# A change to a kernel

A Trainium2 kernel in raw Bass. Each change is traced through the code before it is run; then its result is given, and at the end why.

## The inputs

From the reference program:

~~~python
kernel_name = 'mk_conv_seq_d2_conv_nhwc512_r4_9a4b52'
~~~

The reference program's inputs, by name, type and shape:

~~~text
x: float32 [8, 56, 56, 128]
L0_conv_mlp_h1_w: float32 [896, 448]
L0_conv_mlp_w1_w: float32 [896, 448]
L0_conv_mlp_c_w: float32 [128, 128]
L0_conv_reweight_h_w: float32 [128, 128]
L0_conv_reweight_w_w: float32 [128, 128]
L0_conv_param_h: float32 [1, 448]
L0_conv_param_w: float32 [1, 448]
L1_conv_wq: float32 [128, 128]
L1_conv_bq: float32 [128]
L1_conv_wk: float32 [128, 128]
L1_conv_bk: float32 [128]
L1_conv_wv: float32 [128, 128]
L1_conv_bv: float32 [128]
L1_conv_wo: float32 [128, 128]
L1_conv_bo: float32 [128]
L1_conv_ln_gamma: float32 [128]
L1_conv_ln_beta: float32 [128]
L1_conv_spatial_bias: float32 [59, 59]
~~~

## The kernel

This version passes the check below. Parts that the changes do not touch are left out, as marked.

~~~python
from contextlib import ExitStack
import concourse.bass as bass
import numpy as np
from concourse import mybir
ALU = mybir.AluOpType
ACT = mybir.ActivationFunctionType
AX = mybir.AxisListType
F32 = mybir.dt.float32
F16 = mybir.dt.float16
I32 = mybir.dt.int32
B, H, W, C = 8, 56, 56, 128
GROUPS, S = 8, 16
DIM = H * S
HALF = DIM // 2
Q = HALF // 2
KT = 112
NK = HALF // KT
GP = 64
KR = GP + H
OT = DIM // 128
DIAG = 2 * W - 1
HEADS, DK = 8, 16
HG = 4
NG = HEADS // HG
TOK = H * W
NT = H // 2
QC = 8
CH = QC * W
NC = H // QC
UT = QC // 2
RP = 64
STK = 4 * DK
WIN = DIAG * W
STG_K = (H + QC - 1) * W
# ... lines 35 to 40 stand in the diff
LINKS = 11 + 4 * NEWTON
def constants():
    j = np.arange(Q)
    m = np.arange(HALF)[:, None]
    even = 2 * np.pi * ((2 * m * j) % DIM) / DIM
    odd = 2 * np.pi * (((2 * m + 1) * j) % DIM) / DIM
    e = np.concatenate([np.cos(even), -np.sin(even)], axis=1)
    o = np.concatenate([np.cos(odd), -np.sin(odd)], axis=1)
    e[:, Q] = 1.0 - 2.0 * (np.arange(HALF) % 2)
    o[:, Q] = 0.0
# ... lines 51 to 55 left out
    flags[:, 0] = -1.0 * (p % 32 >= DK)
    flags[:, 1] = -1.0 * (p % STK >= 2 * DK)
    flags[:, 2] = -1.0 * (p >= W)
    flags[:, 3] = 1.0 * (p != 0)
    ident = np.eye(128)
    fold = (p[:KT, None] % W == np.arange(W)[None, :]) * 1.0
    sums = (p[:, None] % 32 == DK) * (p[:, None] // 32 == p[None, :] // 32) * 1.0
    s = np.abs(np.arange(DIAG) - (W - 1))
# ... lines 64 to 69 left out
    return {"dft_even": f(e), "dft_odd": f(o), "inv_t": f(inv), "flags": f(flags), "ident": f(ident),
            "fold": f(fold), "sum_pick": f(sums), "dist_pick": f(pick), "flips": f(flips)}
def prepare_layer0(nc, a, w):
    with ExitStack() as ctx:
        sb = lambda n, s, d=F32: ctx.enter_context(nc.sbuf_tensor(n, s, d))
        sem = lambda n: ctx.enter_context(nc.semaphore(n))
# ... lines 76 to 79 left out
        ps = ctx.enter_context(nc.psum_tensor("prep_ps", [128, 8, 512], F32))
        loaded, cleared = sem("prep_loaded"), sem("prep_cleared")
        tr_ready, tr_copied = sem("prep_tr_ready"), sem("prep_tr_copied")
        g_ready, g_copied = sem("prep_g_ready"), sem("prep_g_copied")
        small_ready, small_copied = sem("prep_small_ready"), sem("prep_small_copied")
        block = ctx.enter_context(nc.Block())
        @block.sync
        def _(sp):
            sp.dma_start(w["ident"][:], a["ident"]).then_inc(loaded, 16)
# ... lines 89 to 95 left out
            for dst, src in (("dft_e", "dft_even"), ("dft_o", "dft_odd")):
                for e in range(2):
                    sp.dma_start(w[dst][GP * e:GP * e + H, :, :],
# ... lines 99 to 103 left out
        def _(pe):
            pe.wait_ge(loaded, 16 * 14)
            for i in range(3):
                last = nc.tensor.transpose(ps[:, 7, 128 * i:128 * i + 128], small[:, i, :], w["ident"][:])
            last.then_inc(small_ready, 1)
            n = 0
            for r in range(2):
                if r:
                    pe.wait_ge(g_copied, 2 * NK)
                for mt in range(NK):
                    for part in range(2):
# ... lines 115 to 117 left out
                        for t in tiles:
                            last = nc.tensor.transpose(ps[0:KT, n % 2, 128 * (t % 4):128 * (t % 4) + 128],
                                                       mlp[r][:, t, mt * KT:(mt + 1) * KT], w["ident"][:])
# ... lines 121 to 134 left out
        def _(act):
            act.wait_ge(small_ready, 1)
            nc.scalar.copy(w["chan_t"][:].rearrange("p i c -> p (i c)"), ps[:, 7, 0:384]).then_inc(small_copied, 1)
            for k in range(4 * NK):
                r, ct, hf = k // (2 * NK), k // 2 % NK, k % 2
                act.wait_ge(g_ready, k + 1)
                nc.scalar.copy(w["G"][r][:, ct, hf * HALF:(hf + 1) * HALF], ps[0:KT, 2 + k % 2, 0:HALF]).then_inc(g_copied, 1)
# ... lines 142 to 158 left out
def layer0(nc, a, w, scr):
    PARTS = 4
    PT = NT // PARTS
    with ExitStack() as ctx:
        sb = lambda n, s, d=F32: ctx.enter_context(nc.sbuf_tensor(n, s, d))
        sem = lambda n: ctx.enter_context(nc.semaphore(n))
# ... lines 165 to 178 left out
        ps = ctx.enter_context(nc.psum_tensor("l0_ps", [128, 8, 512], F32))
        TB, FB, IB = 0, 2, 6
        x_in, x_out = [sem(f"x{r}_in") for r in range(2)], sem("x_out")
        tr_ready = sem("tr_ready")
        zt_act, zt_dve = sem("zt_act"), sem("zt_dve")
        odd_ready, even_ready = sem("odd_ready"), sem("even_ready")
        odd_copied = sem("odd_copied")
        high_ready, squared, masked = sem("high_ready"), sem("squared"), sem("masked")
        y_ready = sem("y_ready")
        inv_ready = sem("inv_ready")
        added, mean_ready, mean_tr, mean_copied = sem("added"), sem("mean_ready"), sem("mean_tr"), sem("mean_copied")
        rew_ready, rew_copied, rew_out = sem("rew_ready"), sem("rew_copied"), sem("rew_out")
        mix_in, mix_out = [sem(f"mix_in{i}") for i in range(2)], sem("mix_out")
        xt_ready, xt_copied, chan_ready = sem("xt_ready"), sem("xt_copied"), sem("chan_ready")
        gap_clear = sem("gap_clear")
        passed = sem("passed")
        pool_step, dve_step, mixed = sem("pool_step"), sem("dve_step"), sem("mixed")
# ... lines 196 to 209 left out
        def _(sp):
            def load_image(b, r):
                sp.dma_start(x[r][:].rearrange("p (t c) -> p t c", c=C),
                             (a["x"] if r else xh)[bass.ds(b, 1)].rearrange("o p t c -> (o p) t c")).then_inc(x_in[r], 16)
# ... lines 214 to 218 left out
            def load_means(b, p):
                for rr in range(2):
                    sp.dma_start(ma[p % 2][rr * W:(rr + 1) * W, :],
                                 scr["rew"][bass.ds(b * 2, 1)].rearrange("o p c -> (o p) c")).then_inc(mix_in[p % 2], 16)
                    hv = scr["rew"][bass.ds(b * 2 + 1, 1)].rearrange("o (j r) c -> r o j c", r=2)[rr, :, p * PT:(p + 1) * PT, :]
                    sp.dma_start(mb[p % 2][rr * W:(rr + 1) * W, :, :], hv.broadcast_to([W, PT, C])).then_inc(mix_in[p % 2], 16)
            def store_branch(b, r):
                sp.wait_ge(added, HEAD + (b * 2 + r + 1) * NI * 2)
                sp.sem_inc(passed, 1)
# ... lines 228 to 230 left out
                sp.sem_inc(passed, 1)
            def store_means(b):
                for r in range(2):
                    sp.wait_ge(rew_copied, b * 2 + r + 1)
                    sp.sem_inc(passed, 1)
                    sp.dma_start(scr["rew"][bass.ds(b * 2 + r, 1)].rearrange("o p c -> (o p) c"), rew[:, r, :]).then_inc(rew_out, 16)
                sp.wait_ge(rew_out, (b * 2 + 2) * 16)
                sp.sem_inc(passed, 1)
                for p in range(2):
                    load_means(b, p)
            def store_mix(b, p):
                n = b * PARTS + p
                sp.wait_ge(mixed, HEAD + n + 1)
                sp.sem_inc(passed, 1)
# ... lines 245 to 248 left out
                sp.sem_inc(passed, 1)
# ... lines 250 to 252 left out
            def image(b, before, more):
# ... lines 254 to 256 left out
                else:
                    store_means(before)
                    sp.wait_ge(mean_ready, before * 2 + 2)
                    sp.sem_inc(passed, 1)
# ... lines 261 to 265 left out
                if more:
                    sp.wait_ge(mean_ready, b * 2 + 1)
                    sp.sem_inc(passed, 1)
# ... lines 269 to 281 left out
        def _(pool):
            def add_squares(b, r):
                for jt in range(2):
                    n = (b * 2 + r) * 2 + jt
                    pool.wait_ge(squared, n * 2 + 2)
                    nc.gpsimd.tensor_tensor(sq_re[:], sq_re[:], sq_im[:], ALU.add).then_inc(masked, 1)
            def mix(b, parts):
                for p in parts:
# ... lines 290 to 296 left out
                    nc.gpsimd.tensor_tensor(mh[i][:], mh[i][:], mw[i][:], ALU.add).then_inc(pool_step, 1)
                    nc.gpsimd.tensor_tensor(mb[i][:], mb[i][:], am, ALU.add).then_inc(pool_step, 1)
# ... lines 299 to 307 left out
        def _(pe):
            def transposes(b, r):
                pe.wait_ge(x_in[r], (b + 1) * 16)
                xv = x[r][:].rearrange("p (t c) -> p c t", c=C)
                for t in range(S):
                    pe.wait_ge(zt_dve if t % 2 else zt_act, HEAD + (b * 2 + r) * NT2 + t // 2)
                    pe.sem_inc(passed, 1)
                    for g in range(GROUPS):
                        last = nc.tensor.transpose(ps[0:H, TB + t % 2, g * W:(g + 1) * W], xv[:, g * S + t, :], w["ident"][0:H, 0:H])
# ... lines 317 to 344 left out
            def reweight(b):
                for r in range(2):
                    pe.wait_ge(mean_ready, b * 2 + r + 1)
                    pe.sem_inc(passed, 1)
                    nc.tensor.transpose(ps[:, TB + r, 0:H], mean[:, r, :], w["ident"][0:H, 0:H]).then_inc(mean_tr, 1)
# ... lines 350 to 361 left out
                        last = nc.tensor.transpose(ps[:, FB + t // 4, KT * (t % 4):KT * (t % 4) + KT], mx[p % 2][:, t, :], w["ident"][0:KT, 0:KT])
# ... lines 363 to 381 left out
            pe.sem_inc(mean_tr, 2)
# ... lines 383 to 388 left out
        def _(act):
            for head in (zt_act, odd_copied):
                act.sem_inc(head, HEAD)
            act.wait_ge(gap_clear, 2)
            def branch(b, r):
                for t in range(NT2):
                    act.wait_ge(tr_ready, (b * 2 + r) * S + 2 * t + 1)
                    e = GP * (t % 2)
                    nc.scalar.copy(zt[0][e:e + H, t // 2, :], ps[0:H, TB, 0:HALF]).then_inc(zt_act, 1)
# ... lines 398 to 408 left out
            def reweight(b):
                for r in range(2):
                    act.wait_ge(mean_tr, 2 + b * 2 + r + 1)
                    nc.scalar.activation(mean_t[:, r, :], ps[:, TB + r, 0:H], ACT.Copy, scale=1.0 / H).then_inc(mean_copied, 1)
                for r in range(2):
                    act.wait_ge(rew_ready, b * 2 + r + 1)
                    nc.scalar.copy(rew[:, r, :], ps[0:H, TB + r, 128:256]).then_inc(rew_copied, 1)
# ... lines 416 to 433 left out
        def _(dve):
            for head in (zt_dve, y_ready, added, mixed):
                dve.sem_inc(head, HEAD)
# ... lines 437 to 440 left out
            def average(b, r):
                dve.wait_ge(mean_tr, b * 2 + r + 1)
                dve.wait_ge(added, HEAD + (b * 2 + r + 1) * NI * 2)
                nc.vector.tensor_reduce(mean[:, r, :], x[r][:].rearrange("p (t c) -> p c t", c=C), AX.X, ALU.add).then_inc(mean_ready, 1)
            def mix(b, parts, start, steps):
                for p in parts:
# ... lines 447 to 455 left out
                    nc.vector.tensor_tensor(mh[i][:], mh[i][:], mw[i][:], ALU.add).then_inc(mixed, 1)
                return steps
            def image(b, before, more):
# ... lines 459 to 464 left out
                for r in range(2):
                    for t in range(NT2):
                        dve.wait_ge(tr_ready, (b * 2 + r) * S + 2 * t + 2)
                        e = GP * (t % 2)
                        nc.vector.tensor_copy(zt[1][e:e + H, t // 2, :], ps[0:H, TB + 1, 0:HALF]).then_inc(zt_dve, 1)
# ... lines 470 to 473 left out
                    for jt in range(2):
# ... lines 475 to 494 left out
                        for im, (lo, hi) in enumerate(((lo_re, hi_re), (lo_im, hi_im))):
                            yv = w["Y"][:, im * 2 + jt, :].rearrange("p (g e) -> p g e", e=GP)[:, :, 0:W]
                            nc.vector.tensor_tensor(yv, lo[:].rearrange("p (g e) -> p g e", e=W),
                                                    hi[:].rearrange("p (g e) -> p g e", e=W), ALU.add).then_inc(y_ready, 1)
                    xg = x[r][:].rearrange("p (t g s) -> p g t s", g=GROUPS, s=S)
                    for i in range(NI):
                        n = (b * 2 + r) * NI + i
                        dve.wait_ge(inv_ready, n + 1)
                        for odd in range(2):
                            g, t0 = (i // 2) * 2 + odd, (i % 2) * (H // 2)
                            dst = xg[:, g, t0:t0 + H // 2, :]
                            nc.vector.tensor_tensor(dst, ps[GP * odd:GP * odd + W, IB + i % 2, 0:HALF].rearrange("p (t s) -> p t s", s=S),
                                                    dst, ALU.add).then_inc(added, 1)
# ... lines 508 to 510 left out
            with dve.Fori(B - 1, B) as b:
                average(b, 1)
                mix(b, range(PARTS), (b + 1) * per_image - 2 * PARTS, 0)
def prepare_windows(nc, a, w, scr):
    with ExitStack() as ctx:
        sb = lambda n, s, d=F32: ctx.enter_context(nc.sbuf_tensor(n, s, d))
        sem = lambda n: ctx.enter_context(nc.semaphore(n))
        N = DIAG * DIAG
# ... lines 519 to 522 left out
        high = sb("high", [KT, 2, 512], F16)
        by_query = sb("by_query", [KT, DIAG - 1, RP], F16)
        ps = ctx.enter_context(nc.psum_tensor("win_ps", [128, 8, 512], F32))
        loaded, picked, copied, kept = sem("win_loaded"), sem("win_picked"), sem("win_copied"), sem("win_kept")
        spread, flipped, rounded, done = sem("win_spread"), sem("win_flipped"), sem("win_rounded"), sem("win_done")
        padded = sem("win_padded")
# ... lines 529 to 534 left out
        def _(sp):
# ... lines 536 to 539 left out
            sp.dma_start(scr["dist"].rearrange("s j -> (s j)").unsqueeze(0), line[:]).then_inc(kept, 16)
            sp.wait_ge(kept, 16)
            t = scr["dist"]
            sp.dma_start(mirrored[:].rearrange("p (s v) -> p s v", v=W),
                         bass.AP(t.tensor, t.offset, [[1, W], [DIAG, DIAG], [1, W]])).then_inc(spread, 16)
            sp.wait_ge(spread, 16)
            sp.wait_ge(done, 2 * len(cuts))
            sp.dma_start(scr["by_query"], by_query[:].rearrange("p s v -> p (s v)")).then_inc(kept, 16)
            sp.wait_ge(kept, 32)
        @block.gpsimd
        def _(pool):
            nc.gpsimd.memset(by_query[:], 0.0).then_inc(padded, 1)
# ... lines 552 to 578 left out
        def _(dve):
            dve.wait_ge(padded, 1)
            for n, (i, m) in enumerate(cuts):
                dve.wait_ge(rounded, n + 1)
                nc.vector.scalar_tensor_tensor(w["by_key"][:, i:i + m], high[:, n % 2, 0:m], w["flags"][0:KT, 2:3],
                                               ps[0:KT, n % 2, 0:m], ALU.mult, ALU.add).then_inc(done, 1)
                dve.wait_ge(flipped, 2 * n + 2)
                m = min(m, query - i)
                nc.vector.tensor_copy(by_query[:, i // W:(i + m) // W, 0:W],
                                      ps[0:KT, 2 + n % 2, 0:m].rearrange("p (s v) -> p s v", v=W)).then_inc(done, 1)
            dve.wait_ge(done, 2 * len(cuts))
def layer1(nc, a, w, scr, out):
    with ExitStack() as ctx:
        sb = lambda n, s, d=F32: ctx.enter_context(nc.sbuf_tensor(n, s, d))
        sem = lambda n: ctx.enter_context(nc.semaphore(n))
        VW = DK + 1
        xc = [sb(f"xc{i}", [KT, UT, C]) for i in range(2)]
        xT = sb("xT", [C, QC * RP])
        qs = sb("qs", [STK, HG, TOK], F16)
        ks = [sb(f"ks{g}", [STK + 1, HG, H * RP], F16) for g in range(NG)]
        v = [sb(f"v{g}", [GP + W, NT * HG * VW + 32 - VW]) for g in range(NG)]
# ... lines 600 to 607 stand in the diff
        wq4, wk4 = sb("wq4", [C, HEADS, STK]), sb("wk4", [C, HEADS, STK])
        wv, wo = sb("wv", [C, C]), sb("wo", [128, NG, C])
        bq4, bk4 = sb("bq4", [128, HG]), sb("bk4", [128, HG])
        bv = sb("bv", [GP + W, C])
        bo, gamma, beta = sb("bo", [KT, C]), sb("gamma", [KT, C]), sb("beta", [KT, C])
        fold16, id16 = sb("fold16", [KT, W], F16), sb("id16", [GP + W, KT], F16)
        sum_pick = sb("sum_pick", [128, 128])
        partial = sb("partial", [GP + W, UT * HG, NC])
        neg_max = sb("neg_max", [GP + W, UT * HG], F16)
        ctx_raw, recip, ctx1, ctx0c = sb("ctx_raw", [128, CH]), sb("recip", [128, CH]), sb("ctx1", [128, CH]), sb("ctx0c", [128, CH])
        ctx0 = sb("ctx0", [128, TOK])
        res_in, res = sb("res_in", [KT, UT, C]), sb("res", [KT, UT, C])
        stat = sb("stat", [KT, 3, UT])
        ps = ctx.enter_context(nc.psum_tensor("l1_ps", [128, 8, 512], F32))
        SB, CB, AB, MB = 0, 4, 5, 7
        loaded, set_up, clear = sem("l1_loaded"), sem("l1_set_up"), sem("clear")
        xc_in, xt_ready = [sem(f"xc{i}_in") for i in range(2)], sem("l1_xt_ready")
# ... lines 625 to 631 stand in the diff
        res_loaded, mixed_in, out_ready, stored, res_free = (sem("res_loaded"), sem("mixed_in"), sem("out_ready"),
                                                             sem("stored"), sem("res_free"))
        norm_step = sem("norm_step")
        passed = sem("l1_passed")
        block = ctx.enter_context(nc.Block())
# ... lines 637 to 643 stand in the diff
        K_LATE, K_NEXT = 4, 6
        K_ROWS = 52
        LAG = 2
        CLEARED = 6
        AHEAD = NC + 1
        C_PREP = NC - 2
        def ahead(k, g, c):
            first = 0 if not isinstance(c, int) else K_LATE if c == NC - 1 else K_NEXT if c == g == 0 else 0
            return max(0, min(MX, -(-MX * (k + 1 - first) // (K_ROWS - 3 - first))))
        rows = lambda t, n=RP: t.rearrange("p (h e) -> p h e", e=n)
        key_rows = lambda g: ks[g][:].rearrange("p h (s e) -> p (h s) e", e=RP)
        def number_sides(last):
            place = {}
            for g in range(NG):
                for c in range(NC):
                    final = last and g == NG - 1
                    if c or g:
                        place[g, c, "sum"] = len(place)
                        if g and c:
                            place[g, c, "mix"] = len(place)
                    for k in range(EX):
                        if k == K_ROWS and not (final and c == NC - 1):
                            place[g, c, "rows"] = len(place)
                        if c == C_PREP and K_PREP <= k < K_PREP + PREP and not final:
                            place[g, c, k - K_PREP] = len(place)
            place["end", "sum"] = len(place)
            place["end", "mix"] = len(place)
            return place
        FIRST = PREP + 1
        PLACES = {last: number_sides(last) for last in (False, True)}
        SIDES = len(PLACES[False])
        def side(b, last, g, c, what):
            place = PLACES[last]
            if g == "end":
                return FIRST + b * SIDES + place["end", what]
            if isinstance(c, int):
                return FIRST + b * SIDES + place[g, c, what]
            return FIRST + b * SIDES + place[g, 1, what] + (c - 1) * (place[g, 2, what] - place[g, 1, what])
        def images(eng, image):
            with eng.Fori(0, B - 1) as b:
                image(b, False)
            image(B - 1, True)
        def chunks(eng, g, last, step):
            final = last and g == NG - 1
            step(0, None if g == 0 else NC - 1, True, False)
            with eng.Fori(1, C_PREP) as c:
                step(c, c - 1, True, False)
            step(C_PREP, C_PREP - 1, True, not final)
            step(NC - 1, NC - 2, not final, False)
        @block.sync
        def _(sp):
            def load(dst, src):
                sp.dma_start(dst, src).then_inc(loaded, 16)
            sp.wait_ge(set_up, 1)
            load(ctx0c[0:KT, 0:W], a["fold"])
            for k in range(4):
                load(wq4[:, :, k * DK:(k + 1) * DK], a["L1_conv_wq"].rearrange("c (h d) -> c h d", d=DK))
                load(wk4[:, :, k * DK:(k + 1) * DK], a["L1_conv_wk"].rearrange("c (h d) -> c h d", d=DK))
            for dst, src in ((bq4, "L1_conv_bq"), (bk4, "L1_conv_bk")):
                for k in range(8):
                    sp.dma_start(dst[k * DK:(k + 1) * DK, :], a[src].rearrange("(m e d) -> e d m", e=2, d=DK)[k // 4],
                                 allow_slow_non_contiguous=True).then_inc(loaded, 16)
            load(wv[:], a["L1_conv_wv"])
            for g in range(NG):
                for j in range(HG):
                    h = g * HG + j
                    load(wo[32 * j:32 * j + DK, g, :], a["L1_conv_wo"][h * DK:(h + 1) * DK, :])
            for r in range(2):
                load(bv[r * GP:r * GP + W, :], a["L1_conv_bv"].partition_broadcast(W))
# ... lines 713 to 734 stand in the diff
                return t[bass.ds(b, 1), bass.ds(c * QC, QC)].rearrange("o (j r) w c -> r (o w) j c", r=2)[r]
            def load_chunk(b, ch):
                for r in range(2):
                    pool.dma_start(xc[ch % 2][r * W:(r + 1) * W, :, :], piece(scr["y"], b, ch, r)).then_inc(xc_in[ch % 2], 16)
            def project(b, G):
                load_chunk(b, 0)
                for ch in range(NC):
                    if ch + 1 < NC:
                        if ch:
                            pool.wait_ge(xt_ready, G * NC + ch)
                            pool.sem_inc(passed, 1)
                        load_chunk(b, ch + 1)
                    for i in range(4):
                        n = G * PJ + ch * 4 + i
                        m = (ch * 4 + i) % 3
                        pool.wait_ge(proj_full, n + 1)
                        pool.sem_inc(passed, 1)
                        nc.gpsimd.tensor_copy(half[m][:], full[m][:]).then_inc(proj_half, 1)
                pool.wait_ge(xt_ready, (G + 1) * NC)
                pool.sem_inc(passed, 1)
            def load_residual(b, c):
                pool.wait_ge(out_ready, HEAD + b * NC + c)
                pool.sem_inc(passed, 1)
                for r in range(2):
                    pool.dma_start(res_in[r * W:(r + 1) * W, :, :], piece(scr["y"], b, c, r)).then_inc(res_loaded, 16)
            def store(b, c):
                n = b * NC + c
                pool.wait_ge(out_ready, HEAD + n + 1)
                pool.sem_inc(passed, 1)
# ... lines 764 to 766 left out
                pool.sem_inc(res_free, 1)
            def outputs(b, first, end):
                with pool.Fori(first, end) as c:
                    load_residual(b, c)
                    store(b, c)
            nc.gpsimd.memset(key_rows(1)[STK:STK + 1, :, 0:W], 1.0).then_inc(clear, 1)
            pool.sem_inc(res_free, HEAD)
            with pool.Fori(0, 1) as b:
                project(b, b)
            def image(b, last):
                project(b, b * NG + 1)
                outputs(b, 0, C_PREP - 1)
                load_residual(b, C_PREP - 1)
                if not last:
                    project(b + 1, b * NG + 2)
                store(b, C_PREP - 1)
                outputs(b, C_PREP, NC)
            images(pool, image)
        @block.tensor
        def _(pe):
            def scores(g, k, between):
                t, pair = k // 2, k % 2
                for e in range(2):
                    j, bank = 2 * pair + e, SB + 2 * pair + e
                    for r, m in enumerate((GP, W)):
                        k0 = (2 * t + r) * RP
                        nc.tensor.matmul(ps[r * GP:r * GP + m, bank, 0:CH], ks[g][:, j, k0:k0 + m], q_exp[:, j, :],
                                         start=True, stop=True)
                    for r in range(2):
                        s0 = (H - 1 - 2 * t - r) * W
                        last = nc.tensor.matmul(ps[r * GP:r * GP + W, bank, 0:CH], fold16[:], win_exp[:, s0:s0 + CH],
                                                start=False, stop=True, skip_group_check=True)
                    if e == 0:
                        between()
                last.then_inc(exp_ready, 1)
            def weigh(g, k):
                t, pair = k // 2, k % 2
                for e in range(2):
                    j = 2 * pair + e
                    v0 = (t * HG + j) * VW
# ... lines 807 to 826 stand in the diff
                pe.wait_ge(side_free, HEAD + n)
                for j in range(HG):
                    for u in range(UT):
                        last = nc.tensor.matmul(ps[32 * j:32 * j + 1, MB, u * KT:(u + 1) * KT],
                                                neg_max[:, u * HG + j:u * HG + j + 1], id16[:], start=True, stop=True)
                last.then_inc(side_ready, 1)
            def project(G, g, t, n):
                ch, i = t // 6, t % 6
                pe.wait_ge(side_free, HEAD + n)
                if i == 0:
                    in_buffer = (NC + 1 - ch % 2) // 2
                    pe.wait_ge(xc_in[ch % 2], (G * in_buffer + ch // 2 + 1) * 32)
                    for u in range(UT):
                        last = nc.tensor.transpose(ps[:, MB, u * KT:(u + 1) * KT], xc[ch % 2][:, u, :], w["ident"][0:KT, 0:KT])
                    last.then_inc(side_ready, 1)
                elif i < 5:
                    h = g * HG + 2 * ((i - 1) // 2)
                    nc.tensor.matmul(ps[:, MB, 0:CH], (wk4 if i % 2 == 0 else wq4)[:, h:h + 2, :].rearrange("c h k -> c (h k)"),
                                     rows(xT[:])[:, :, 0:W], start=True, stop=True).then_inc(side_ready, 1)
                else:
                    for u in range(UT):
                        last = nc.tensor.matmul(ps[0:GP + W, MB, u * HG * DK:(u + 1) * HG * DK], xT[:, u * 2 * RP:u * 2 * RP + GP + W],
                                                wv[:, g * HG * DK:(g + 1) * HG * DK], start=True, stop=True)
                    last.then_inc(side_ready, 1)
            def spread_sums(n_chunk, n):
                pe.wait_ge(ctx_copied, n_chunk + 1)
                pe.wait_ge(side_free, HEAD + n)
                nc.tensor.matmul(ps[:, MB, 0:CH], sum_pick[:], ctx_raw[:], start=True, stop=True).then_inc(side_ready, 1)
            def mix(n_chunk, n):
                pe.wait_ge(ctx_ready, HEAD + n_chunk + 1)
                pe.wait_ge(side_free, HEAD + n)
                for u in range(UT):
                    for gg, cx in enumerate((ctx0c, ctx1)):
                        last = nc.tensor.matmul(ps[0:KT, MB, u * C:(u + 1) * C], cx[:, u * KT:(u + 1) * KT],
                                                wo[:, gg, :], start=gg == 0, stop=gg == 1)
                last.then_inc(side_ready, 1)
            pe.sem_inc(exp_ready, HEAD)
            pe.sem_inc(score_ready, AHEAD)
            pe.sem_inc(pv_done, 4)
            pe.wait_ge(set_up, 2)
            with pe.Fori(0, 1) as z:
                for t in range(PREP):
                    project(z, 0, t, z + t)
# ... lines 870 to 876 stand in the diff
                    G = b * NG + g
                    def step(c, before, maxima, projections):
                        n = G * NC + c
                        m = n + 1
                        for k in range(EX):
                            tiles = iter(range(ahead(k - 1, g, c), ahead(k, g, c)) if maxima else ())
                            def next_max():
                                i = next(tiles, None)
# ... lines 885 to 891 stand in the diff
                                next_max()
                                if before is not None:
                                    pe.wait_ge(exp_done, 2 + n * EX)
                                    for i in (EX - 2, EX - 1):
                                        weigh(g if not (isinstance(c, int) and c == 0) else 1 - g, i)
                            pe.wait_ge(exp_done, 2 + n * EX + k - 1)
                            if k == 0:
                                pe.wait_ge(staged_exp, HEAD + (n + 1) * 2)
                            scores(g, k, next_max)
                            next_max()
# ... lines 902 to 909 left out
                            if k == K_MIX and before is not None and g and not (isinstance(c, int) and c == 0):
                                mix(n - 1, side(b, last, g, c, "mix"))
                            if maxima:
                                if k == K_ROWS:
                                    turn_rows(m, side(b, last, g, c, "rows"))
                            if projections and K_PREP <= k < K_PREP + PREP:
                                project(G + 1, 1 - g, k - K_PREP, side(b, last, g, c, k - K_PREP))
                    pe.wait_ge(v_done, (G + 1) * NC)
                    chunks(pe, g, last, step)
                n = b * NG * NC + NG * NC - 1
# ... lines 920 to 926 left out
        def _(act):
            def project(G, g, t, n):
                ch, i = t // 6, t % 6
                if i == 0:
                    act.wait_ge(side_ready, n + 1)
                    nc.scalar.copy(rows(xT[:])[:, :, 0:W], rows(ps[:, MB, 0:CH], W)).then_inc(side_free, 1)
                    act.wait_ge(side_free, HEAD + n + 1)
                    act.sem_inc(xt_ready, 1)
                elif i < 5:
# ... lines 936 to 938 left out
                    if pn >= 3:
                        act.wait_ge(proj_done, G * PJ + pn - 2)
                    nc.scalar.activation(full[pn % 3][:], ps[:, MB, 0:CH], ACT.Identity,
                                         bias=(bk4 if is_k else bq4)[:, m:m + 1],
                                         scale=1.0 if is_k else DK ** -0.5).then_inc(proj_full, 1)
                    act.wait_ge(proj_full, G * PJ + pn + 1)
                    act.sem_inc(side_free, 1)
            def copy_rows(n):
                act.wait_ge(side_ready, n + 1)
                for j in (2, 3):
                    nc.scalar.copy(q_max[STK:STK + 1, j, :], ps[32 * j:32 * j + 1, MB, 0:CH]).then_inc(row_copied, 1)
            def copy_context(n):
                act.wait_ge(pv_done, 4 + (n + 1) * EX)
                act.wait_ge(ctx_ready, HEAD + n)
                nc.scalar.copy(ctx_raw[:], ps[:, CB, 0:CH]).then_inc(ctx_copied, 1)
            act.sem_inc(exp_done, 2)
            act.sem_inc(side_free, HEAD)
            act.wait_ge(set_up, 2)
            with act.Fori(0, 1) as z:
# ... lines 958 to 960 left out
            def image(b, last):
                for g in range(NG):
                    G = b * NG + g
                    def step(c, before, maxima, projections):
                        n = G * NC + c
                        for k in range(EX):
# ... lines 967 to 971 left out
                            nc.scalar.activation(p[k % 4][:], ps[0:GP + W, bank:bank + 2, 0:CH], ACT.Exp).then_inc(exp_done, 1)
                            if maxima and k == K_ROWS:
                                copy_rows(side(b, last, g, c, "rows"))
                            if projections and K_PREP <= k < K_PREP + PREP:
                                project(G + 1, 1 - g, k - K_PREP, side(b, last, g, c, k - K_PREP))
                    chunks(act, g, last, step)
                copy_context(b * NG * NC + NG * NC - 1)
            images(act, image)
        @block.vector
        def _(dve):
# ... lines 982 to 987 stand in the diff
            nc.vector.memset(xT[:], 0.0)
            for g in range(NG):
                nc.vector.memset(key_rows(g)[:, :, W:RP], 0.0).then_inc(clear, 1)
            nc.vector.memset(key_rows(0)[STK:STK + 1, :, 0:W], 1.0).then_inc(clear, 1)
            dve.wait_ge(clear, CLEARED)
            for g in range(NG):
                for r in range(2):
                    nc.vector.memset(v[g][r * GP:r * GP + W, 0:NT * HG * VW].rearrange("p (t d) -> p t d", d=VW)[:, :, DK:VW], 1.0)
            dve.wait_ge(loaded, 16 * LOADS)
# ... lines 997 to 1004 stand in the diff
                ch, i = t // 6, t % 6
                if 1 <= i < 5:
                    pn = ch * 4 + i - 1
                    is_k, m = i % 2 == 0, (i - 1) // 2
                    dve.wait_ge(proj_half, G * PJ + pn + 1)
                    for e in range(2):
                        part = slice(STK * e, STK * e + STK)
                        dst = (rows(ks[g][0:STK, 2 * m + e, :])[:, ch * QC:(ch + 1) * QC, 0:W] if is_k
                               else rows(qs[0:STK, 2 * m + e, :], W)[:, ch * QC:(ch + 1) * QC, :])
                        last = nc.vector.scalar_tensor_tensor(dst, rows(half[pn % 3][part, :], W),
                                                              w["flags"][part, 0:1] if is_k else w["flags"][part, 1:2],
                                                              rows(full[pn % 3][part, :], W), ALU.mult, ALU.add)
                    last.then_inc(proj_done, 1)
            def add_values(g, t, n):
                ch, i = t // 6, t % 6
                if i == 5:
                    dve.wait_ge(side_ready, n + 1)
                    nc.vector.tensor_tensor(
                        v[g][:, 0:NT * HG * VW].rearrange("p (t h d) -> p t h d", h=HG, d=VW)[:, ch * UT:(ch + 1) * UT, :, 0:DK],
                        ps[0:GP + W, MB, 0:UT * HG * DK].rearrange("p (t h d) -> p t h d", h=HG, d=DK),
                        bv[:, g * HG * DK:(g + 1) * HG * DK].rearrange("p (h d) -> p h d", d=DK).unsqueeze(1).broadcast_to([GP + W, UT, HG, DK]),
                        ALU.add).then_inc(v_done, 1)
# ... lines 1027 to 1046 stand in the diff
            def copy_rows(m, n):
                dve.wait_ge(side_ready, n + 1)
                dve.wait_ge(staged_max, m + 1)
                for j in (0, 1):
                    nc.vector.tensor_copy(q_max[STK:STK + 1, j, :], ps[32 * j:32 * j + 1, MB, 0:CH]).then_inc(row_copied, 1)
                dve.wait_ge(row_copied, (m + 1) * HG)
                dve.sem_inc(side_free, 1)
            def invert(piece, n_chunk, n):
                cut = slice(piece * KT, (piece + 1) * KT)
                if piece == 0:
# ... lines 1057 to 1059 left out
            def normalise_context(g, c, n_chunk):
                dve.wait_ge(recip_done, (n_chunk + 1) * UT)
                dve.sem_inc(side_free, 1)
                if g == 0:
                    nc.vector.tensor_tensor(ctx0[:, bass.ds(c * CH, CH)], ctx_raw[:], recip[:], ALU.mult).then_inc(ctx_ready, 1)
                else:
                    nc.vector.tensor_copy(ctx0c[:], ctx0[:, bass.ds(c * CH, CH)])
                    nc.vector.tensor_tensor(ctx1[:], ctx_raw[:], recip[:], ALU.mult).then_inc(ctx_ready, 1)
            def norm(n, n_side):
# ... lines 1069 to 1074 left out
                spread = lambda t: t.unsqueeze(2).broadcast_to([KT, UT, C])
                each = lambda t: t[:].unsqueeze(1).broadcast_to([KT, UT, C])
# ... lines 1077 to 1080 left out
                nc.vector.tensor_tensor(res[:], ps[0:KT, MB, :].rearrange("p (u c) -> p u c", c=C),
                                        res_in[:], ALU.add).then_inc(mixed_in, 1)
                yield
                dve.wait_ge(mixed_in, HEAD + n + 1)
                dve.sem_inc(side_free, 1)
                link(nc.vector.tensor_tensor(res[:], res[:], each(bo), ALU.add))
                yield
                after()
                link(nc.vector.tensor_reduce(stat[:, 0, :], res[:], AX.X, ALU.add))
# ... lines 1090 to 1100 left out
                link(nc.vector.tensor_reduce(stat[:, 1, :], res_in[:], AX.X, ALU.add))
# ... lines 1102 to 1104 left out
                link(nc.vector.tensor_scalar(var, stat[:, 1, :], 1.0 / C, LN_EPS, ALU.mult, ALU.add))
# ... lines 1106 to 1110 left out
                link(nc.vector.tensor_scalar(y.bitcast(I32), y.bitcast(I32), -1, RSQRT_GUESS, ALU.mult, ALU.add))
                yield
                for _ in range(NEWTON):
# ... lines 1114 to 1120 left out
                    link(nc.vector.tensor_scalar(t, t, -0.5, 1.5, ALU.mult, ALU.add))
# ... lines 1122 to 1133 left out
                nc.vector.tensor_tensor(res[:], res_in[:], each(beta), ALU.add).then_inc(out_ready, 1)
                yield
            with dve.Fori(0, 1) as z:
                for t in range(PREP):
                    add_values(0, t, z + t)
                    if t % 6 == 5:
                        dve.wait_ge(v_done, z + t // 6 + 1)
                        dve.sem_inc(side_free, 1)
                    if t >= LAG:
                        split(z, 0, t - LAG)
                for t in range(PREP - LAG, PREP):
# ... lines 1145 to 1153 stand in the diff
                stage_exp(z, z)
            def image(b, last):
                for g in range(NG):
                    G = b * NG + g
                    def step(c, before, maxima, projections):
                        n = G * NC + c
                        m = n + 1
                        cross = isinstance(c, int) and c == 0
                        g_before = 1 - g if cross else g
                        if g or not (isinstance(c, int) and c == 0):
                            stage_exp(n, c)
                        if maxima:
                            if isinstance(c, int) and c == NC - 1:
                                dve.wait_ge(proj_done, (G + 2) * PJ)
                                stage_max(m, b * 0)
                            else:
                                stage_max(m, c + 1)
                        finish = norm(b * NC + before, side(b, last, g, c, "mix")) if before is not None and g_before else None
# ... lines 1172 to 1178 stand in the diff
                                    copy_rows(m, side(b, last, g, c, "rows"))
                            if before is not None:
                                if K_RECIP <= k < K_RECIP + UT:
                                    invert(k - K_RECIP, n - 1, side(b, last, g, c, "sum"))
                                if k == K_RECIP + UT:
                                    normalise_context(g_before, before, n - 1)
                                if finish and k >= K_NORM:
                                    next(finish, None)
                            if projections and k >= K_PREP:
                                t = k - K_PREP
                                if t < PREP:
                                    add_values(1 - g, t, side(b, last, g, c, t))
                                if t < PREP and t % 6 == 5:
                                    dve.wait_ge(v_done, (G + 1) * NC + t // 6 + 1)
                                    dve.sem_inc(side_free, 1)
                                if t >= LAG:
                                    split(G + 1, 1 - g, t - LAG)
                        if projections:
                            for t in range(EX - K_PREP - LAG, PREP):
                                split(G + 1, 1 - g, t)
                            dve.wait_ge(proj_done, (G + 2) * PJ)
                            stage_pick(m + 1, b * 0)
                        elif isinstance(c, int) and c == NC - 1 and maxima:
                            stage_pick(m + 1, b * 0 + 1)
                        elif not isinstance(c, int) or c == 0:
                            stage_pick(m + 1, c + 2)
                    chunks(dve, g, last, step)
                n = b * NG * NC + NG * NC - 1
                if not last:
                    stage_exp(n + 1, b * 0)
                for piece in range(UT):
                    invert(piece, n, side(b, last, "end", 0, "sum"))
                normalise_context(1, b * 0 + NC - 1, n)
                for _ in norm(b * NC + NC - 1, side(b, last, "end", 0, "mix")):
                    pass
            images(dve, image)
def two_layers(nc, a, out):
    h1 = nc.dram_tensor("h1_scratch", [B, H, W, C], F32, kind="Internal").ap()
    w1 = nc.dram_tensor("w1_scratch", [B, H, W, C], F32, kind="Internal").ap()
    y = nc.dram_tensor("y_scratch", [B, H, W, C], F32, kind="Internal").ap()
    rew = nc.dram_tensor("rew_scratch", [2 * B, H, C], F32, kind="Internal").ap()
    dist = nc.dram_tensor("dist_scratch", [DIAG, DIAG], F32, kind="Internal").ap()
    by_query = nc.dram_tensor("by_query_scratch", [KT, (DIAG - 1) * RP], F16, kind="Internal").ap()
    scr = {"h1": h1, "w1": w1, "y": y, "rew": rew, "dist": dist, "by_query": by_query}
    with ExitStack() as whole:
        keep = lambda c, n, s, d=F32: c.enter_context(nc.sbuf_tensor(n, s, d))
        w = {"ident": keep(whole, "ident_sb", [128, 128]), "flags": keep(whole, "flags_sb", [128, 4])}
        with ExitStack() as first:
            w["G"] = [keep(first, f"G{r}", [KT, NK, DIM]) for r in range(2)]
# ... lines 1228 to 1230 left out
            w["Y"] = keep(first, "Y", [KT, NK, GROUPS * GP])
            prepare_layer0(nc, a, w)
            layer0(nc, a, w, scr)
        w["by_key"] = keep(whole, "by_key", [KT, WIN], F16)
        prepare_windows(nc, a, w, scr)
        layer1(nc, a, w, scr, out)
# ... lines 1237 to 1239 left out
def kernel(**inputs):
# ... lines 1241 to 1251 left out
    out = nc.dram_tensor("out_0", (B, H, W, C), _mybir.dt.from_np(_np.dtype("float32")), kind="ExternalOutput").ap()
# ... lines 1253 to 1255 left out
~~~

## The check

Each version is built for the chip and then run in the instruction-level simulator with its race detector on. The run must end, and the outputs must be finite and agree with the reference within bounds. A version can fail by a data race, a semaphore race, a deadlock, NaN or inf, wrong values, a read of memory that it has not written, or a refusal by the build. The simulator fills memory that was never written with NaN and refuses most reads of bytes that still belong to an earlier tile. The race detector takes semaphore waits and drains, with what follows from them, as order. Queue order serves between TensorE's matmuls and transposes, except in the row-tile case below; on another engine it does not order a compute instruction's write after an earlier compute instruction's read, whatever the distance. It also counts as data races, when nothing orders them, two engines on one PSUM bank and 32-partition quadrant, reads included; two matmuls from different row tiles of one tiling mode into one bank and quadrant; and two Pool instructions in which different Q7 cores both read or both write the same 16 partitions, the cores being counted from each operand's start partition. A wait on an engine's compute instruction covers its earlier compute instructions. Most reads of SBUF or PSUM bytes last written under another tensor's name are refused, padding included.

## Change 1, to the kernel above

~~~diff
--- before.py
+++ after.py
@@ -35,6 +35,7 @@
 STG_Q = (H + QC - 2) * RP
 DIST = 59
 LN_EPS = 1e-5
+LOWEST = -3.0e38
 HEAD = 1
 RSQRT_GUESS = 0x5F3759DF
 NEWTON = 4
@@ -600,8 +601,9 @@
         p = [sb(f"p{i}", [GP + W, 2, CH]) for i in range(4)]
         q_max = sb("q_max", [STK + 1, HG, CH], F16)
         q_exp = sb("q_exp", [STK + 1, HG, CH], F16)
-        q_pick = sb("q_pick", [128, HG, CH], F16)
-        key_win = [sb(f"key_win{i}", [DK + KT, STG_Q], F16) for i in range(2)]
+        q_pick = sb("q_pick", [STK + 1, HG, CH], F16)
+        by_query, query_win = sb("by_query_sb", [GP + W, (DIAG - 1) * RP], F16), sb("query_win", [GP + W, STG_Q], F16)
+        scores_sum = sb("scores_sum", [GP + W, CH], F16)
         win_exp = sb("win_exp", [KT, STG_K], F16)
         full = [sb(f"full{i}", [128, CH]) for i in range(3)]
         half = [sb(f"half{i}", [128, CH], F16) for i in range(3)]
@@ -625,7 +627,7 @@
         side_ready, side_free = sem("side_ready"), sem("side_free")
         proj_full, proj_half, proj_done, v_done = sem("proj_full"), sem("proj_half"), sem("proj_done"), sem("v_done")
         staged_max, staged_pick, staged_exp = sem("staged_max"), sem("staged_pick"), sem("staged_exp")
-        win_in, keys_in = [sem(f"win_in{i}") for i in range(2)], [sem(f"keys_in{i}") for i in range(2)]
+        staged_win = sem("staged_win")
         score_ready, max_done, neg_ready, row_copied = sem("score_ready"), sem("max_done"), sem("neg_ready"), sem("row_copied")
         exp_ready, exp_done, pv_done = sem("exp_ready"), sem("exp_done"), sem("pv_done")
         ctx_copied, recip_done, ctx_ready = sem("ctx_copied"), sem("recip_done"), sem("ctx_ready")
@@ -637,7 +639,7 @@
         EX = NT * 2
         MX = NT * HG
         PJ = NC * 4
-        LOADS = 8 + 16 + 1 + HEADS + 2 + 3 + 2
+        LOADS = 8 + 16 + 1 + HEADS + 2 + 3 + 2 + 2
         K_CTX, K_SUM, K_RECIP, K_MIX, K_NORM = 2, 3, 5, 10, 11
         K_PREP = 12
         PREP = NC * 6
@@ -713,22 +715,8 @@
             for dst, src in ((bo, "L1_conv_bo"), (gamma, "L1_conv_ln_gamma"), (beta, "L1_conv_ln_beta")):
                 load(dst[:], a[src].partition_broadcast(KT))
             load(sum_pick[:], a["sum_pick"])
-            sp.wait_ge(clear, CLEARED)
-            with sp.Fori(0, B) as b:
-                for g in range(NG):
-                    G = b * NG + g
-                    with sp.Fori(0, NC) as c:
-                        for i in range(UT * HG):
-                            u, j = i // HG, i % HG
-                            sp.wait_ge(score_ready, ((G * NC + c) * UT * HG + i - 1) * NC + AHEAD)
-                            sp.sem_inc(passed, 1)
-                            if i < 2:
-                                sp.dma_start(key_win[i][DK:DK + KT, :],
-                                             scr["by_query"][:, bass.ds((H - QC - c * QC) * RP, STG_Q)]).then_inc(win_in[i], 16)
-                                sp.wait_ge(proj_done, (G + 1) * PJ)
-                                sp.sem_inc(passed, 1)
-                            s0 = (QC - 2 - 2 * u) * RP
-                            sp.dma_start(key_win[i % 2][0:DK, s0:s0 + H * RP], ks[g][0:DK, j, :]).then_inc(keys_in[i % 2], 16)
+            for r in range(2):
+                load(by_query[r * GP:r * GP + W, :], scr["by_query"][r * W:(r + 1) * W, :])
         @block.gpsimd
         def _(pool):
             def piece(t, b, c, r):
@@ -807,20 +795,15 @@
                     last = nc.tensor.matmul(ps[32 * j:32 * j + 32, CB, 0:CH], v[g][:, v0:v0 + 32], p[k % 4][:, e, :],
                                             start=t == 0, stop=t == NT - 1, skip_group_check=True)
                 last.then_inc(pv_done, 1)
-            def max_scores(m, i):
+            def max_scores(m, g, i):
                 tile, kc = i // NC, i % NC
-                u, j, place = tile // HG, tile % HG, tile % 2
-                if i in (0, NC):
-                    pe.wait_ge(win_in[place], (m + 1) * 16)
-                if kc == 0:
-                    pe.wait_ge(keys_in[place], (m * UT * HG // 2 + tile // 2 + 1) * 16)
+                u, j = tile // HG, tile % HG
                 if i >= 2:
                     pe.wait_ge(max_done, m * MX + i - 1)
-                s0 = QC * kc - 2 * u + QC - 2
                 for r, wide in enumerate((GP, W)):
                     q0 = u * KT + r * W
                     last = nc.tensor.matmul(ps[r * GP:r * GP + wide, AB + i % 2, 0:CH], q_pick[:, j, q0:q0 + wide],
-                                            rows(key_win[place][:])[:, s0:s0 + QC, 0:W], start=True, stop=True)
+                                            rows(ks[g][:, j, :])[:, kc * QC:(kc + 1) * QC, 0:W], start=True, stop=True)
                 last.then_inc(score_ready, 1)
             def turn_rows(m, n):
                 pe.wait_ge(neg_ready, m + 1)
@@ -870,7 +853,7 @@
                 pe.wait_ge(proj_done, PJ)
                 pe.wait_ge(staged_pick, 1)
                 for i in range(MX):
-                    max_scores(z, i)
+                    max_scores(z, 0, i)
                 turn_rows(z, z + PREP)
             def image(b, last):
                 for g in range(NG):
@@ -885,7 +868,7 @@
                                 if i == 0:
                                     pe.wait_ge(staged_pick, m + 1)
                                 if i is not None:
-                                    max_scores(m, i)
+                                    max_scores(m, 1 - g if isinstance(c, int) and c == NC - 1 else g, i)
                             if k % 2 == 0:
                                 next_max()
                             if k == 0:
@@ -982,6 +965,7 @@
             for head in (ctx_ready, mixed_in, staged_exp, out_ready):
                 dve.sem_inc(head, HEAD)
             nc.vector.memset(wo[:], 0.0)
+            nc.vector.memset(by_query[:], 0.0)
             nc.vector.memset(bv[:], 0.0).then_inc(set_up, 1)
             for t in v:
                 nc.vector.memset(t[:], 0.0).then_inc(clear, 1)
@@ -997,8 +981,7 @@
             nc.vector.tensor_copy(fold16[:], ctx0c[0:KT, 0:W])
             nc.vector.tensor_copy(id16[:, 0:W], w["ident"][0:GP + W, 0:W])
             nc.vector.tensor_copy(id16[:, W:KT], w["ident"][0:GP + W, GP:GP + W])
-            nc.vector.tensor_copy(q_pick[:].rearrange("p h (u q) -> p (h u) q", q=KT),
-                                  w["ident"][:, DK:DK + KT].unsqueeze(1).broadcast_to([128, HG * UT, KT]))
+            nc.vector.memset(q_pick[STK:STK + 1], 0.0)
             nc.vector.tensor_scalar(bq4[:], bq4[:], DK ** -0.5, None, ALU.mult).then_inc(set_up, 1)
             dve.wait_ge(set_up, 2)
             def split(G, g, t):
@@ -1027,20 +1010,28 @@
             def stage_max(m, c):
                 dve.wait_ge(staged_exp, HEAD + m * 2)
                 nc.vector.tensor_copy(q_max[0:STK], qs[:, :, bass.ds(c * CH, CH)]).then_inc(staged_max, 1)
+                dve.wait_ge(max_done, m * MX)
+                dve.sem_inc(passed, 1)
+                nc.vector.tensor_copy(query_win[:], by_query[:, bass.ds((H - QC) * RP - c * (QC * RP), STG_Q)]).then_inc(staged_win, 1)
             def stage_pick(m, c):
                 dve.wait_ge(neg_ready, m)
                 dve.sem_inc(passed, 1)
-                nc.vector.tensor_copy(q_pick[0:DK], qs[0:DK, :, bass.ds(c * CH, CH)]).then_inc(staged_pick, 1)
+                nc.vector.tensor_copy(q_pick[0:STK], qs[:, :, bass.ds(c * CH, CH)]).then_inc(staged_pick, 1)
             def stage_exp(n, c):
                 dve.wait_ge(exp_ready, HEAD + n * EX)
                 dve.wait_ge(row_copied, (n + 1) * HG)
                 nc.vector.tensor_copy(q_exp[:], q_max[:]).then_inc(staged_exp, 1)
                 nc.vector.tensor_copy(win_exp[:], w["by_key"][:, bass.ds(c * QC * W, STG_K)]).then_inc(staged_exp, 1)
-            def find_max(i, base):
+            def find_max(i, base, m):
                 tile, kc = i // NC, i % NC
+                s0 = QC * kc - 2 * (tile // HG) + QC - 2
+                if i == 0:
+                    dve.wait_ge(staged_win, m + 1)
                 dve.wait_ge(score_ready, AHEAD + base + i + 1)
-                nc.vector.tensor_reduce(partial[:, tile, kc:kc + 1], ps[0:GP + W, AB + i % 2, 0:CH], AX.X,
-                                        ALU.max).then_inc(max_done, 1)
+                dve.sem_inc(passed, 1)
+                nc.vector.tensor_tensor_reduce(rows(scores_sum[:], W), rows(ps[0:GP + W, AB + i % 2, 0:CH], W),
+                                               rows(query_win[:])[:, s0:s0 + QC, 0:W], 1.0, LOWEST, ALU.add, ALU.max,
+                                               partial[:, tile, kc:kc + 1]).then_inc(max_done, 1)
             def join_max(m):
                 dve.wait_ge(max_done, (m + 1) * MX)
                 nc.vector.tensor_reduce(neg_max[:], partial[:], AX.X, ALU.max, negate=True).then_inc(neg_ready, 1)
@@ -1145,9 +1136,9 @@
                     split(z, 0, t)
                 dve.wait_ge(proj_done, PJ)
                 stage_max(z, z)
-                nc.vector.tensor_copy(q_pick[0:DK], qs[0:DK, :, 0:CH]).then_inc(staged_pick, 1)
+                nc.vector.tensor_copy(q_pick[0:STK], qs[:, :, 0:CH]).then_inc(staged_pick, 1)
                 for i in range(MX):
-                    find_max(i, z)
+                    find_max(i, z, z)
                 join_max(z)
                 copy_rows(z, z + PREP)
                 stage_pick(z + 1, z + 1)
@@ -1172,7 +1163,7 @@
                         for k in range(EX):
                             if maxima:
                                 for i in range(ahead(k - 1, g, c), ahead(k, g, c)):
-                                    find_max(i, m * MX)
+                                    find_max(i, m * MX, m)
                                 if k == K_ROWS - 3:
                                     join_max(m)
                                 if k == K_ROWS:
~~~

### Trace

1. The hunks in order.
- Adds `LOWEST = -3.0e38`.
- `q_pick` goes from 128 to 65 partitions. `key_win[2]` leaves; `by_query` [120, 7040] F16, `query_win` [120, 3968] F16 and `scores_sum` [120, 448] F16 arrive.
- `win_in` and `keys_in` leave; `staged_win` arrives.
- `LOADS` grows by 2.
- The SP loop that filled `key_win` leaves; two loads of `by_query` arrive.
- PE `max_scores` gains `g` and takes `ks[g]` as moving operand, still in banks AB = 5 and 6. Both callers change.
- DVE gains a memset of `by_query` and a memset of `q_pick` row 64.
- `stage_max` also copies a window to `query_win`; `stage_pick` copies 64 rows.
- `find_max` becomes an add with a max reduction. Its callers pass `m`.

2. Arithmetic of the new product. In `split`, K rows have flag -1 where p % 32 >= 16 (hi, lo, hi, lo); q rows have it where p % 64 >= 32 (hi, hi, lo, lo). The 64-row product therefore sums all four hi/lo terms. Row 64 of `ks` is ones in 0:W and `q_pick[STK:STK+1]` is 0.0, so it contributes 0. The old product used only hi·hi, so the new maximum is closer to the exp scores.

3. Window alignment. The old code put the keys at row QC-2-2u and read at 8kc-2u+6, hence key rows 8kc to 8kc+7; the new slice `kc * QC:(kc + 1) * QC` names the same. The window slice keeps s0 = 8kc-2u+6: kc=0,u=3 gives 0; kc=3,u=1 gives 28; kc=6,u=0 gives 54, ending at 62 of 62. The column start is 3072-512c: c=0 ends at 7040 of 7040, c=6 starts at 0. Partition r*64+q receives DRAM row r*56+q, matching PSUM partition r*GP+q. All agree.

4. Do partitions 56 to 63 bring NaN? The r=0 matmul has M=64, so PSUM rows 56–63 hold finite scores of the next queries. `nc.vector.memset(by_query[:], 0.0)` covers rows 56–63, which the DMAs leave alone. `neg_max` stays finite there and no NaN enters the `id16` matmul.

5. Order of `by_query`. The memset precedes the `bv` memset that increments `set_up`; SP begins with `sp.wait_ge(set_up, 1)`. The count was 8+16+1+8+2+3+2 = 40, with fold and `sum_pick` as the last 2; two more loads make 42. `dve.wait_ge(loaded, 16 * LOADS)` precedes the first `stage_max`. The DRAM scratch was stored before `sp.wait_ge(kept, 32)` in the previous phase.

6. Removed waits. The SP loop waited for `clear`, `score_ready` and `proj_done`. Is PE's direct read of `ks` ordered? In the prelude PE waits `proj_done, PJ` and `staged_pick, 1`. At c=6, the next G's keys are read with `1 - g`; i==0 waits `staged_pick, m + 1`, which DVE issues at the end of step 5 after `dve.wait_ge(proj_done, (G + 2) * PJ)`. Row 64 of `ks[1]` is Pool's; DVE waits `clear, CLEARED` (2+2+1+1 = 6) before `set_up` reaches 2, for which PE waits. Ordered.

7. Does `split` overwrite keys still being read? In step 5 it writes `ks[1-g]`, while maxima for chunk 6 read `ks[g]`. The last maxima on `ks[1-g]` were joined one group earlier by `dve.wait_ge(max_done, (m + 1) * MX)`. No overlap.

8. `q_pick` and `qs`. `stage_pick` waits `neg_ready, m`, meaning all 112 maxima of the previous chunk were consumed. The chunk indices: prelude 0 then 1, step 0 gives 2, step 4 gives 6, step 5 gives next 0, step 6 gives next 1. Its read of `qs` at the end of step 4 precedes the first `split` of step 5 through `staged_pick`, PE, `score_ready` and `find_max`. The `stage_max` read of `qs` is covered by `staged_win, m + 1` at i==0.

9. `query_win`. Before the copy, `dve.wait_ge(max_done, m * MX)` means 0 for m=0, 112 for m=1, and every earlier reader is finished. `staged_win` reaches m+1 after the call for m, matching the wait. There is no cycle, since those increments come from DVE's earlier work.

10. PSUM pairing. PE writes bank 5+i%2 after `max_done >= m*112+i-1`, which is the completion of `find_max(i-2)`. For i of 0 or 1, `staged_pick` follows `neg_ready`. With AHEAD=8, the DVE wait is 8+base+i+1, matching PE's head increment. Both column blocks use K=65, so one row tile, as in `scores`.

11. `find_max` operands: one PSUM tensor input F32, one SBUF input F16 starting at partition 0, shapes [120, 8, 56] on all three; the reduction is max with an F32 result. No rule on the Trainium skill's VectorE page forbids that mix. The signature's handling by the builder is not printed. `scores_sum` is rewritten by each call: call i is ordered behind call i-2 only. It is never read, and both writes come from one engine's in-order stream; the stated check names a write after an earlier read, which does not occur here. Write after write remains a small open risk. `partial` columns are distinct, and `join_max` waits for all.

12. Space in bytes per partition, unpadded. xc 4096, xT 2048, qs 25088, ks 57344, v 15352, p 14336, three q buffers 10752, by_query 14080, query_win 7936, scores_sum 896, win_exp 7056, full 5376, half 2688, wq4 and wk4 4096, wv and wo 1536, bq4 and bk4 32, bv 512, bo/gamma/beta 1536, fold16 and id16 336, sum_pick 512, partial 448, neg_max 32, four ctx buffers 7168, ctx0 12544, res pair 4096, stat 48. That is 199944. With ident 512, flags 16 and by_key 12432: 212904.

13. Is that below the limit? The Trainium skill's SBUF page gives 224 KiB less 16 KiB, about 208 KiB = 212992. The margin is 88 bytes. Rounding each tensor to 32 bytes would add 8+16+32+16+16+16+16 = 120 and overrun by 32; whether raw allocations round like that is not printed. The exact total fits, so this is a real but unproven risk.

14. `passed` gains about 112×112 increments, comparable with `score_ready`'s own 12552, and nothing waits on it.

15. Weighing. No certain fault was found. The risks are the build's space check at 88 bytes, then the unread `scores_sum` rewrites. The riskiest new access, PE reading `ks[1-g]` directly, is closed by `dve.wait_ge(proj_done, (G + 2) * PJ)` before `stage_pick`. The forecast is a pass.

Verdict before the run: it passes the check (chance of passing: 69 in 100).

### Result

The version was refused by the build.

~~~text
AssertionError: ran out of SBUF while allocating tensor res (dt.float32[112, 4, 128]); need 2048B, have 1920B (base=227424, top=229344)
  line 1244, in kernel: two_layers(nc, args, out)
  line 1227, in two_layers: layer1(nc, a, w, scr, out)
  line 621, in layer1: res_in, res = sb("res_in", [KT, UT, C]), sb("res", [KT, UT, C])
  line 593, in <lambda>: sb = lambda n, s, d=F32: ctx.enter_context(nc.sbuf_tensor(n, s, d))
~~~

## Trying a fix

Step 13 named this space risk. The message leaves `res` 1920 of 2048 bytes, 128 short, and `stat` still needs 48. `scores_sum`, an added 896-byte tensor that nothing reads, can leave: the elementwise sums can overwrite their own PSUM input, whose next matmul already waits for `max_done`.

~~~diff
--- before.py
+++ after.py
@@ -604,5 +604,4 @@
         q_pick = sb("q_pick", [STK + 1, HG, CH], F16)
         by_query, query_win = sb("by_query_sb", [GP + W, (DIAG - 1) * RP], F16), sb("query_win", [GP + W, STG_Q], F16)
-        scores_sum = sb("scores_sum", [GP + W, CH], F16)
         win_exp = sb("win_exp", [KT, STG_K], F16)
         full = [sb(f"full{i}", [128, CH]) for i in range(3)]
@@ -1030,5 +1029,5 @@
                 dve.wait_ge(score_ready, AHEAD + base + i + 1)
                 dve.sem_inc(passed, 1)
-                nc.vector.tensor_tensor_reduce(rows(scores_sum[:], W), rows(ps[0:GP + W, AB + i % 2, 0:CH], W),
+                nc.vector.tensor_tensor_reduce(rows(ps[0:GP + W, AB + i % 2, 0:CH], W), rows(ps[0:GP + W, AB + i % 2, 0:CH], W),
                                                rows(query_win[:])[:, s0:s0 + QC, 0:W], 1.0, LOWEST, ALU.add, ALU.max,
                                                partial[:, tile, kc:kc + 1]).then_inc(max_done, 1)
~~~

Removing 896 bytes covers the missing 128 and the 48 of `stat`, or 64 if padded, leaving about 704. The PSUM output is F32 and matches its input element for element; the next `start=True` matmul waits for `max_done`, so the unordered `scores_sum` rewrites vanish too. The main risk is hidden behind the allocation: how the builder takes `tensor_tensor_reduce` with these arguments, including an in-place PSUM output. Chance of passing: 70 in 100.

The patched version passed the check.

The run confirms that dropping `scores_sum` cures the shortage and that the build and the simulator accept the PSUM output written in place; it was not run on a chip. Nothing of the change's new maximum is given up. "already waits for `max_done`" holds directly for `i >= 2`; for `i` of 0 or 1 the order comes through `neg_ready` and `staged_pick`. Whether the single `scores_sum` would have failed the race check was not run.

## Why change 1 failed

Each raw allocation must fit between `base` and `top`, as the message shows. The change drops two `key_win` buffers of 7936 bytes and adds 14080, 7936 and 896, so it grows by 7040 bytes, while the whole kernel ends 192 over with sizes rounded to 32. Before it, the same sum left 6848 bytes free. That rounding, with 16512 bytes beneath the printed tensors, is inferred.

On a chip. The build refuses this version, so no program exists and nothing reaches a chip.

The trace in hindsight. Step 13 went wrong. It took "208 KiB = 212992" as exact, although the Trainium skill's SBUF page writes ≈208 KiB, and called 88 bytes a fit. "The exact total fits" is false even without rounding: 212904 bytes above the 16512 beneath end at 229416, 72 bytes past the message's `top`. The same step worked out that 32-byte rounding adds 120 bytes and overruns by 32, then set this aside as not printed, and step 15 forecast a pass. Step 12's total of 212904 recounts correctly.

Step 11 left open the rewrites of the single `scores_sum`, where call i is ordered behind i-2 but not i-1. The patched version does not have this: each call writes into the PSUM bank that it reads, and calls i and i-2, which share a bank, are ordered through `max_done` and `score_ready`.

To carry over. When a change swaps SBUF buffers in a nearly full raw kernel, sum all live tensors with each size rounded up to 32 bytes and treat the roughly 208 KiB as an upper bound. A margin of some tens of bytes before rounding is a likely build refusal and should not be counted as a fit.
